# A change to a kernel

A Trainium2 kernel in raw Bass. Each change is traced through the code before it is run; then its result is given, and at the end why.

## The inputs

From the reference program:

~~~python
kernel_name = 'mk_dlrm_tower_d1_rec_r8_e8b203'
~~~

The reference program's inputs, by name, type and shape:

~~~text
dense_ctx: float32 [512, 16]
ids: int32 [512, 48]
tbl_0: float32 [1250, 32]
tbl_1: float32 [125000, 32]
tbl_2: float32 [125000, 32]
tbl_3: float32 [1000, 32]
tbl_4: float32 [125000, 32]
tbl_5: float32 [1000, 32]
tbl_6: float32 [12500, 32]
tbl_7: float32 [1000, 32]
tbl_8: float32 [1250, 32]
tbl_9: float32 [12500, 32]
tbl_10: float32 [1250, 32]
tbl_11: float32 [125000, 32]
tbl_12: float32 [1250, 32]
tbl_13: float32 [1000, 32]
tbl_14: float32 [12500, 32]
tbl_15: float32 [1000, 32]
tbl_16: float32 [1250, 32]
tbl_17: float32 [1000, 32]
tbl_18: float32 [1250, 32]
tbl_19: float32 [1250, 32]
tbl_20: float32 [1250, 32]
tbl_21: float32 [1000, 32]
tbl_22: float32 [12500, 32]
tbl_23: float32 [125000, 32]
tbl_24: float32 [1000, 32]
tbl_25: float32 [12500, 32]
tbl_26: float32 [1000, 32]
tbl_27: float32 [125000, 32]
tbl_28: float32 [1000, 32]
tbl_29: float32 [1000, 32]
tbl_30: float32 [1250, 32]
tbl_31: float32 [12500, 32]
tbl_32: float32 [12500, 32]
tbl_33: float32 [12500, 32]
tbl_34: float32 [1250, 32]
tbl_35: float32 [12500, 32]
tbl_36: float32 [12500, 32]
tbl_37: float32 [1000, 32]
tbl_38: float32 [1250, 32]
tbl_39: float32 [12500, 32]
tbl_40: float32 [1250, 32]
tbl_41: float32 [1250, 32]
tbl_42: float32 [1250, 32]
tbl_43: float32 [1000, 32]
tbl_44: float32 [1250, 32]
tbl_45: float32 [12500, 32]
tbl_46: float32 [12500, 32]
tbl_47: float32 [1250, 32]
W_top1: float32 [208, 512]
b_top1: float32 [512]
W_top2: float32 [512, 256]
b_top2: float32 [256]
W_top3: float32 [256, 1]
L0_rec_W0: float32 [2304, 128]
L0_rec_b0: float32 [128]
L0_rec_W1: float32 [3072, 128]
L0_rec_b1: float32 [128]
~~~

## The kernel

This version passes the check below.

~~~python
import numpy as np
from contextlib import ExitStack
import concourse.bass as bass
from concourse import mybir
F32 = mybir.dt.float32
F32R = mybir.dt.float32r
I32 = mybir.dt.int32
ALU = mybir.AluOpType
ACT = mybir.ActivationFunctionType
AX = mybir.AxisListType
B, F, K, C = 512, 48, 32, 128
HID = C // 2
DENSE = 16
N1, N2 = 512, 256
P = 128
NBLK = B // P
KT = 4
COLS = KT * P
TILES = B * K // COLS
U, V = 8, 16
NA = F // U
NBX, NBY = F // V, HID // V
MIX = NA
SHIFTS = U // 2 + 1
RIGHT = [("x", 1), ("x", 2), ("x", 0), ("x", "mix"), ("y", 0), ("y", 1), ("y", 2), ("y", 3)]
NG, NGX, NGY = len(RIGHT), NBX + 1, NBY
BANKS = 4
assert NGX % BANKS == 0 and NGY % BANKS == 0
PAIRS0 = [((0, 0), (0, 1)), ((0, 1), (2, 3)), ((1, 1), (0, 1)), ((1, 1), (2, 4)), ((2, 3), (0, MIX))]
PAIRS1 = [((NGX + b, NGX + b), (2 * i, 2 * i + 1)) for b in range(NBY) for i in range(NA // 2)]
PAIRS = PAIRS0 + PAIRS1
NP0, NP1, NP = len(PAIRS0), len(PAIRS1), len(PAIRS)
FIRST = [min(j for j in range(NP) if g in PAIRS[j][0]) for g in range(NG)]
LAST = [max(j for j in range(NP) if g in PAIRS[j][0]) for g in range(NG)]
KIND = "PDPNPDPNPDNNPDPNP"
assert len(KIND) == NP
SPLIT = [j for j in range(NP) if KIND[j] != "N"]
NATIVE = [j for j in range(NP) if KIND[j] == "N"]
RING = 6
SLOT = [j % RING for j in range(NP0)] + [j % RING for j in range(NP1)]
assert NP0 <= RING and NP1 % RING == 0
GATHERS_PER_STEP = 7
ROW_BLOCKS = 2
TPB = TILES // NBLK
LEFTS = 3
SP_LOOP_FROM = 5
LOOP_FROM = 5
assert LOOP_FROM % 2 == 1 and TILES % 2 == 0 and (TILES - SP_LOOP_FROM) % LEFTS == 0 and SP_LOOP_FROM >= LEFTS
PE_TRANSPOSE = 1
PE_MIX = 9
PE_RIGHT = [13, 14, 16, 16, 1, 4, 6, 10]
ACT_ROWS = 0
ACT_HIGH_X = 4
ACT_MIX = 10
ACT_RELU0 = 8
ACT_RELU1 = 3
DVE_LOW_Y = 12
DVE_LOW_X = 6
DVE_SUM1 = 4
DVE_SUM0 = 1
DVE_LATE = 2
PICK_RIGHT = {0: 0, 1: 1, 2: 2, 3: 3, "mix": 4}
PICK_MIX = 5
NPICK = 6
def pair_index(s, j):
    if isinstance(s, int):
        if s == 0:
            return j
        if s == TILES:
            return NP * s - NP1 + j - NP0
    return s * NP + (j - NP1)
def count(kinds, s, j):
    n0 = sum(1 for x in range(NP0) if KIND[x] in kinds)
    n1 = sum(1 for x in range(NP0, NP) if KIND[x] in kinds)
    here = sum(1 for x in range(j + 1) if KIND[x] in kinds)
    if isinstance(s, int):
        if s == 0:
            return here
        if s == TILES:
            here -= n0
    return s * (n0 + n1) + (here - n1)
def group_index(s, g):
    if isinstance(s, int):
        if s == 0:
            return g
        if s == TILES:
            return NG * s - NGY + g - NGX
    return s * NG + (g - NGY)
def before(s, j, here):
    at = s if isinstance(s, int) else LOOP_FROM
    x, y = at, j
    while x >= 0:
        y -= 1
        if y < 0:
            x, y = x - 1, NP - 1
        if x >= 0 and present(x, y) and here(y):
            return pair_index(s, j) - (pair_index(at, j) - pair_index(x, y) - 1)
    return None
def present(s, j):
    if isinstance(s, int):
        return 0 <= s <= TILES and not (s == 0 and j >= NP0) and not (s == TILES and j < NP0)
    return True
def steps(engine, step):
    for s in range(-1, LOOP_FROM):
        step(s, s // 2, s % 2)
    with engine.Fori(0, (TILES - 1 - LOOP_FROM) // 2) as i:
        step(i * 2 + LOOP_FROM, i + LOOP_FROM // 2, 1)
        step(i * 2 + LOOP_FROM + 1, i + LOOP_FROM // 2 + 1, 0)
    for s in (TILES - 1, TILES):
        step(s, s // 2, s % 2)
def has(s, lo, hi):
    return not isinstance(s, int) or lo <= s <= hi
def build(nc, ids, dense, tables, w0, b0, w1, b1, wt1, bt1, wt2, bt2, wt3, pick_c, mix_rows_c, factors_c, out):
    with ExitStack() as ctx:
        def sb(name, shape, dt):
            return ctx.enter_context(nc.sbuf_tensor(name, shape, dt))
        def pb(name, shape, dt):
            return ctx.enter_context(nc.psum_tensor(name, shape, dt))
        def sem(name):
            return ctx.enter_context(nc.semaphore(name))
        mix_rows = sb("mix_rows", [P, 2], I32)
        factors = sb("factors", [P, 2], F32)
        idx = sb("idx", [P, NBLK, F], I32)
        rows = sb("rows", [P, F, ROW_BLOCKS * K], F32)
        rows_t = sb("rows_t", [P, KT, P], F32)
        ident = sb("ident", [P, P], F32)
        pick = sb("pick", [P, NPICK, P], F32R)
        xs = sb("xs", [P, COLS], F32R)
        x_full = sb("x_full", [HID, COLS], F32)
        left = sb("left", [P, LEFTS * NA, COLS], F32)
        left_mix = sb("left_mix", [P, COLS], F32)
        y = sb("y", [P, 2, COLS], F32)
        ys = sb("ys", [P, 2, COLS], F32R)
        z = sb("z", [P, 2, COLS], F32)
        prod = sb("prod", [P, RING, 2, COLS], F32)
        prod_hi = sb("prod_hi", [P, RING, 2, COLS], F32R)
        prod_lo = sb("prod_lo", [P, RING, 2, COLS], F32R)
        w_full = sb("w_full", [P, max(1, len(NATIVE)), 2, C], F32)
        w_hi = sb("w_hi", [P, len(SPLIT), 2, C], F32R)
        w_lo = sb("w_lo", [P, len(SPLIT), 2, C], F32R)
        sums0 = sb("sums0", [P, TILES // 2, P], F32)
        sums1 = sb("sums1", [P, TILES // 2, P], F32)
        bias0 = sb("bias0", [P, 1], F32)
        bias1 = sb("bias1", [P, 1], F32)
        top1 = sb("top1", [P, 2, N1], F32)
        top2 = sb("top2", [P, N1 // P, N2], F32)
        top3 = sb("top3", [P, N2 // P], F32)
        tbias1 = sb("tbias1", [P, N1 // P], F32)
        tbias2 = sb("tbias2", [P, N2 // P], F32)
        dense_in = sb("dense_in", [P, NBLK, DENSE], F32)
        h_in = sb("h_in", [P, 2, B], F32)
        h1 = left[:, 0:N1 // P, :]
        h2 = left[:, NA:NA + N2 // P, :]
        y_out = z[0:1, 0, :]
        pick_f = sums1[:, 0:NPICK, :]
        w0_fg = prod[:, 0:3].rearrange("p r e c -> p (r e c)")[:, 0:NA * NBX * C] \
            .rearrange("p (a b c) -> p a b c", a=NA, b=NBX)
        w0_gf = prod[:, 3:6].rearrange("p r e c -> p (r e c)")[:, 0:NA * NBX * C] \
            .rearrange("p (a b c) -> p a b c", a=NA, b=NBX)
        w1_fh = left[:, 0:NA].rearrange("p a c -> p (a c)").rearrange("p (a b c) -> p a b c", a=NA, b=NBY)
        w0_mix = left[:, NA, 0:2 * C].rearrange("p (o c) -> p o c", o=2)
        def weight(j):
            found = []
            for g, a in zip(*PAIRS[j]):
                of, b = RIGHT[g]
                found.append(w0_mix[:, 0, :] if a == MIX else (w0_fg if of == "x" else w1_fh)[:, a, b, :])
            return found
        acc0 = pb("acc0", [P, COLS], F32)
        acc1 = pb("acc1", [P, COLS], F32)
        right = pb("right", [P, BANKS, COLS], F32)
        stage = pb("stage", [P, 2, COLS], F32)
        ids_in = sem("ids_in")
        gathered = [sem(f"gathered{m}") for m in range(NBLK)]
        x_stored = sem("x_stored")
        x_saved = sem("x_saved")
        left_in = sem("left_in")
        w0_in = sem("w0_in")
        w1_in = sem("w1_in")
        mix_in = sem("mix_in")
        mix_w_in = sem("mix_w_in")
        factors_in = sem("factors_in")
        pick_in = sem("pick_in")
        small_in = sem("small_in")
        dense_inn = sem("dense_inn")
        consts = sem("consts")
        picks = sem("picks")
        pad0 = sem("pad0")
        w_sum = sem("w_sum")
        w_his = sem("w_his")
        w_los = sem("w_los")
        dense_t = sem("dense_t")
        dense_c = sem("dense_c")
        zeroed = sem("zeroed")
        tile_in = sem("tile_in")
        rows_t_ready = sem("rows_t_ready")
        transposed = sem("transposed")
        x_hi = sem("x_hi")
        x_lo = sem("x_lo")
        mix_made = sem("mix_made")
        mix_ready = sem("mix_ready")
        right_ready = sem("right_ready")
        multiplied = sem("multiplied")
        hi_ready = sem("hi_ready")
        lo_by_dve = sem("lo_by_dve")
        lo_by_pool = sem("lo_by_pool")
        contracted = sem("contracted")
        y_ready = sem("y_ready")
        y_hi = sem("y_hi")
        y_lo = sem("y_lo")
        z_ready = sem("z_ready")
        summed0 = sem("summed0")
        summed1 = sem("summed1")
        h_ready = sem("h_ready")
        top_mm = sem("top_mm")
        top_act = sem("top_act")
        stored = sem("stored")
        block = ctx.enter_context(nc.Block())
        x_dram = nc.dram_tensor("x_dram", (LEFTS, F, COLS), F32, kind="Internal").ap()
        W0_DMAS = 2 * sum(2 * b + 1 for b in range(NBX))
        W1_DMAS = NA * NBY
        @block.sync
        def _(sp):
            sp.dma_start(idx[:], ids.rearrange("(m p) f -> p m f", p=P)).then_inc(ids_in, 16)
            sp.dma_start(mix_rows[:], mix_rows_c).then_inc(mix_in, 16)
            sp.dma_start(factors[:], factors_c).then_inc(factors_in, 16)
            sp.dma_start(pick_f, pick_c).then_inc(pick_in, 16)
            sp.dma_start(dense_in[:], dense.rearrange("(m p) d -> p m d", p=P)).then_inc(dense_inn, 16)
            for b in range(NBX):
                for a in range(2 * b + 1):
                    sp.dma_start(w0_fg[:, a, b, :], w0.rearrange("(a u b v) c -> a b v u c", a=NA, u=U, b=NBX)[a, b]) \
                        .then_inc(w0_in, 16)
                    sp.dma_start(w0_gf[:, a, b, :], w0.rearrange("(b v a u) c -> a b v u c", b=NBX, v=V, a=NA)[a, b]) \
                        .then_inc(w0_in, 16)
            sp.dma_start(bias0[:], b0.rearrange("(p o) -> p o", o=1)).then_inc(small_in, 16)
            sp.dma_start(bias1[:], b1.rearrange("(p o) -> p o", o=1)).then_inc(small_in, 16)
            sp.dma_start(tbias1[:], bt1.rearrange("(p n) -> p n", p=P)).then_inc(small_in, 16)
            sp.dma_start(tbias2[:], bt2.rearrange("(p n) -> p n", p=P)).then_inc(small_in, 16)
            sp.dma_start(top3[:], wt3.rearrange("(p n) o -> p (n o)", p=P)).then_inc(small_in, 16)
            sp.dma_start(top2[:], wt2.rearrange("(p n) c -> p n c", p=P)).then_inc(small_in, 16)
            sp.dma_start(top1[:, 1, :], wt1[HID:HID + P, :]).then_inc(small_in, 16)
            sp.wait_ge(zeroed, 1)
            sp.dma_start(top1[HID:P, 0, :], wt1[0:HID, :]).then_inc(small_in, 16)
            sp.dma_start(top1[0:DENSE, 0, :], wt1[HID + P:HID + P + DENSE, :]).then_inc(small_in, 16)
            def save_and_copy(tile, slot, first=False):
                sp.wait_ge(x_stored, tile(1, 1))
                sp.dma_start(x_dram[slot], x_full[0:F, :]).then_inc(x_saved, 16)
                sp.wait_ge(x_saved, tile(16, 16))
                if first:
                    sp.wait_ge(left_in, 16 * NA)
                for a in range(NA):
                    sp.dma_start(left[:, slot * NA + a, :],
                                 x_dram[slot, U * a:U * (a + 1), :].unsqueeze(0).broadcast_to([V, U, COLS])) \
                        .then_inc(left_in, 16)
            for t in range(SP_LOOP_FROM):
                save_and_copy(lambda a, b, t=t: a * t + b, t % LEFTS, t == 1)
            with sp.Fori(0, (TILES - SP_LOOP_FROM) // LEFTS) as i:
                for n in range(LEFTS):
                    save_and_copy(lambda a, b, n=n: i * (a * LEFTS) + (a * (SP_LOOP_FROM + n) + b),
                                  (SP_LOOP_FROM + n) % LEFTS)
            sp.wait_ge(top_act, 3)
            sp.dma_start(out.rearrange("b o -> o b"), y_out).then_inc(stored, 16)
            sp.wait_ge(stored, 16)
        @block.gpsimd
        def _(pool):
            def gather(m, f):
                nc.gpsimd.indirect_dma_start(
                    rows[:, f, m % ROW_BLOCKS * K:(m % ROW_BLOCKS + 1) * K], None, tables[f],
                    bass.IndirectOffsetOnAxis(ap=idx[:, m, f:f + 1], axis=0)).then_inc(gathered[m], 16)
            pool.wait_ge(ids_in, 16)
            nc.gpsimd.memset(ident[:], 0.0).then_inc(consts, 1)
            pool.wait_ge(consts, 1)
            nc.gpsimd.affine_select(out=ident[:], in_=ident[:], compare_op=ALU.not_equal, fill=1.0, base=0,
                                    pattern=[[-1, P]], channel_multiplier=1).then_inc(consts, 1)
            pool.wait_ge(mix_in, 16)
            for f in range(F):
                gather(0, f)
                if f in (8, 9):
                    nc.gpsimd.indirect_dma_start(
                        w0_mix[:, f - 8, :], None, w0,
                        bass.IndirectOffsetOnAxis(ap=mix_rows[:, f - 8:f - 7], axis=0)).then_inc(mix_w_in, 16)
            def step(s, gathers=()):
                pairs = [j for j in range(NP) if KIND[j] == "P" and present(s, j)]
                gathers = list(gathers)
                for j in pairs:
                    for m, f in gathers[:1]:
                        gather(m, f)
                    gathers = gathers[1:]
                    pool.wait_ge(hi_ready, count("DP", s, j))
                    nc.gpsimd.tensor_tensor(prod_lo[:, SLOT[j]], prod[:, SLOT[j]],
                                            prod_hi[:, SLOT[j]].bitcast(F32), ALU.subtract) \
                        .then_inc(lo_by_pool, 1)
                for m, f in gathers:
                    gather(m, f)
            def admit():
                pool.sem_inc(tile_in, 1)
            pool.wait_ge(gathered[0], 16 * F)
            for t in range(TPB):
                admit()
            queue = [(m, f) for m in range(1, NBLK) for f in range(F)]
            last_gather_step = (NBLK - 1) * TPB
            for s in range(last_gather_step):
                m = s // TPB + 1
                mine = [q for q in queue if q[0] == m][:GATHERS_PER_STEP]
                queue = [q for q in queue if q not in mine]
                if mine and mine[0][1] == 0 and m >= ROW_BLOCKS:
                    pool.wait_ge(rows_t_ready, (m - ROW_BLOCKS + 1) * TPB)
                step(s, mine)
                if s % TPB == TPB - 2:
                    pool.wait_ge(gathered[m], 16 * F)
                    for t in range(TPB):
                        admit()
            assert not queue
            with pool.Fori(last_gather_step, TILES) as s:
                step(s)
            step(TILES)
        @block.tensor
        def _(pe):
            pe.wait_ge(consts, 2)
            pe.wait_ge(dense_inn, 16)
            for m in range(NBLK):
                last = nc.tensor.transpose(acc0[0:DENSE, m * P:(m + 1) * P], dense_in[:, m, :], ident[:])
            last.then_inc(dense_t, 1)
            pe.wait_ge(picks, 1)
            pe.wait_ge(w_his, 1)
            pe.wait_ge(w_los, 1)
            pe.wait_ge(dense_c, 1)
            def transpose(t):
                pe.wait_ge(rows_t_ready, t + 1)
                if has(t, 1, TILES):
                    pe.wait_ge(x_stored, t)
                    pe.wait_ge(x_hi, t)
                    pe.wait_ge(x_lo, t)
                for k in range(KT):
                    last = nc.tensor.transpose(stage[:, 0, k * P:(k + 1) * P], rows_t[:, k, :], ident[:])
                last.then_inc(transposed, 1)
            def make_mix(t):
                pe.wait_ge(x_hi, t + 1)
                pe.wait_ge(x_lo, t + 1)
                if has(t, 1, TILES):
                    pe.wait_ge(mix_ready, t)
                nc.tensor.matmul(stage[:, 1, :], pick[:, PICK_MIX, :], xs[:], start=True, stop=True) \
                    .then_inc(mix_made, 1)
            def make_right(s, par, g):
                done = before(s, FIRST[g], lambda j: any(x != g and (x - g) % BANKS == 0 for x in PAIRS[j][0]))
                if done is not None:
                    pe.wait_ge(multiplied, done)
                if g == NGX:
                    pe.wait_ge(y_hi, s)
                    pe.wait_ge(y_lo, s)
                src = xs[:] if g < NGX else ys[:, (par + 1) % 2, :]
                nc.tensor.matmul(right[:, g % BANKS, :], pick[:, PICK_RIGHT[RIGHT[g][1]], :], src,
                                 start=True, stop=True).then_inc(right_ready, 1)
            def contract(s, j):
                layer = int(j >= NP0)
                acc = (acc0, acc1)[layer][:]
                first, final = (j == 0, j == NP0 - 1) if layer == 0 else (j == NP0, j == NP - 1)
                if j == 0 and has(s, 1, TILES):
                    pe.wait_ge(y_ready, s)
                    pe.wait_ge(y_hi, s)
                if j == NP0 and has(s, 2, TILES):
                    pe.wait_ge(z_ready, s - 1)
                slot = SLOT[j]
                if KIND[j] == "N":
                    pe.wait_ge(multiplied, pair_index(s, j) + 1)
                    n = NATIVE.index(j)
                    for e in range(2):
                        last = nc.tensor.matmul(acc, w_full[:, n, e, :], prod[:, slot, e, :],
                                                start=(first and e == 0), stop=(final and e == 1))
                else:
                    n = SPLIT.index(j)
                    pe.wait_ge(hi_ready, count("DP", s, j))
                    for e in range(2):
                        nc.tensor.matmul(acc, w_hi[:, n, e, :], prod_hi[:, slot, e, :],
                                         start=(first and e == 0), stop=False)
                        nc.tensor.matmul(acc, w_lo[:, n, e, :], prod_hi[:, slot, e, :], start=False, stop=False)
                    if KIND[j] == "D":
                        pe.wait_ge(lo_by_dve, count("D", s, j))
                    else:
                        pe.wait_ge(lo_by_pool, count("P", s, j))
                    for e in range(2):
                        last = nc.tensor.matmul(acc, w_hi[:, n, e, :], prod_lo[:, slot, e, :],
                                                start=False, stop=(final and e == 1))
                last.then_inc(contracted, 1)
            def step(s, half, par):
                for j in range(NP):
                    for ahead in (0, 1):
                        t = s + ahead
                        if not has(t, 0, TILES - 1):
                            continue
                        here = j + NP * (1 - ahead)
                        if PE_TRANSPOSE == here and has(t, 2, TILES):
                            transpose(t)
                        if PE_MIX == here and has(t, 1, TILES):
                            make_mix(t)
                        for g in range(NGX):
                            if PE_RIGHT[g] == here and has(t, 1, TILES):
                                make_right(t, (par + ahead) % 2, g)
                    for g in range(NGX, NG):
                        if PE_RIGHT[g] == j and has(s, 1, TILES):
                            make_right(s, par, g)
                    if present(s, j):
                        contract(s, j)
            transpose(0)
            make_mix(0)
            for g in range(NGX):
                make_right(0, 0, g)
            transpose(1)
            steps(pe, step)
            pe.wait_ge(small_in, 16 * 9)
            pe.wait_ge(h_ready, 3)
            banks = [acc0[:], acc1[:], stage[:, 0, :], stage[:, 1, :]]
            for n in range(N1 // P):
                for c in range(2):
                    last = nc.tensor.matmul(banks[n], top1[:, c, :].rearrange("p (m n) -> p n m", m=P)[:, n, :],
                                            h_in[:, c, :], start=(c == 0), stop=(c == 1))
            last.then_inc(top_mm, 1)
            pe.wait_ge(top_act, 1)
            for n in range(N2 // P):
                for c in range(N1 // P):
                    last = nc.tensor.matmul(right[:, n, :],
                                            top2[:, c, :].rearrange("p (m n) -> p n m", m=P)[:, n, :],
                                            h1[:, c, :], start=(c == 0), stop=(c == N1 // P - 1))
            last.then_inc(top_mm, 1)
            pe.wait_ge(top_act, 2)
            for c in range(N2 // P):
                last = nc.tensor.matmul(right[0:1, 2, :], top3[:, c:c + 1], h2[:, c, :],
                                        start=(c == 0), stop=(c == N2 // P - 1))
            last.then_inc(top_mm, 1)
        @block.vector
        def _(dve):
            nc.vector.memset(rows_t[:], 0.0).then_inc(pad0, 1)
            nc.vector.memset(top1[:, 0, :], 0.0)
            nc.vector.memset(h_in[:, 0, :], 0.0).then_inc(zeroed, 1)
            dve.wait_ge(pick_in, 16)
            nc.vector.tensor_copy(pick[:], pick_f).then_inc(picks, 1)
            dve.wait_ge(zeroed, 1)
            dve.wait_ge(dense_t, 1)
            nc.vector.tensor_copy(h_in[0:DENSE, 0, :], acc0[0:DENSE, :]).then_inc(dense_c, 1)
            dve.wait_ge(w0_in, 16 * W0_DMAS)
            for b in range(NBX):
                nc.vector.tensor_tensor(w0_fg[:, 0:2 * b + 1, b, :], w0_fg[:, 0:2 * b + 1, b, :],
                                        w0_gf[:, 0:2 * b + 1, b, :], ALU.add).then_inc(w_sum, 1)
            dve.wait_ge(mix_w_in, 32)
            nc.vector.tensor_tensor(w0_mix[:, 0, :], w0_mix[:, 0, :], w0_mix[:, 1, :], ALU.add).then_inc(w_sum, 1)
            dve.wait_ge(factors_in, 16)
            dve.wait_ge(w_sum, NBX + 1)
            for b in range(NBX):
                nc.vector.tensor_scalar(w0_fg[:, 2 * b, b, :], w0_fg[:, 2 * b, b, :], factors[:, 0:1], None,
                                        ALU.mult).then_inc(w_sum, 1)
            nc.vector.tensor_scalar(w0_mix[:, 0, :], w0_mix[:, 0, :], factors[:, 1:2], None, ALU.mult) \
                .then_inc(w_sum, 1)
            dve.wait_ge(w_his, 1)
            dve.wait_ge(w1_in, 16 * W1_DMAS)
            for n, j in enumerate(SPLIT):
                for e, w in enumerate(weight(j)):
                    last = nc.vector.tensor_tensor(w_lo[:, n, e, :], w, w_hi[:, n, e, :].bitcast(F32),
                                                   ALU.subtract)
            last.then_inc(w_los, 1)
            def low_x(t):
                dve.wait_ge(x_stored, t + 1)
                dve.wait_ge(x_hi, t + 1)
                nc.vector.tensor_tensor(xs[HID:P, :], x_full[:], xs[0:HID, :].bitcast(F32),
                                        ALU.subtract).then_inc(x_lo, 1)
            def low_y(s, par):
                dve.wait_ge(y_hi, s + 1)
                dve.wait_ge(y_ready, s + 1)
                nc.vector.tensor_tensor(ys[HID:P, par, :], y[0:HID, par, :], ys[0:HID, par, :].bitcast(F32),
                                        ALU.subtract).then_inc(y_lo, 1)
            def multiply(s, lb, j):
                g, a = PAIRS[j]
                if j in FIRST:
                    dve.wait_ge(right_ready, group_index(s, max(g)) + 1)
                if j == 0:
                    dve.wait_ge(left_in, 16 * NA * (s + 1))
                if MIX in a:
                    dve.wait_ge(mix_ready, s + 1)
                free = before(s, j, lambda x: SLOT[x] == SLOT[j])
                if free is not None:
                    dve.wait_ge(contracted, free)
                if MIX in a:
                    for e in range(2):
                        last = nc.vector.tensor_tensor(
                            prod[:, SLOT[j], e, :], right[:, g[e] % BANKS, :],
                            left_mix[:] if a[e] == MIX else one(left, lb[0] * NA + a[e]), ALU.mult)
                    last.then_inc(multiplied, 1)
                    return
                x = g[0] % BANKS
                if g[0] == g[1]:
                    r = right[:, x, :].unsqueeze(1).broadcast_to([P, 2, COLS])
                else:
                    r = right[:, x:x + 2, :]
                two = left[:, bass.ds(lb[j >= NP0] * NA + a[0], 2, a[1] - a[0]), :]
                nc.vector.tensor_tensor(prod[:, SLOT[j]], r, two, ALU.mult).then_inc(multiplied, 1)
            def one(tensor, n):
                return tensor[:, bass.ds(n, 1), :].rearrange("p o c -> p (o c)")
            def low(s, j):
                dve.wait_ge(hi_ready, count("DP", s, j))
                nc.vector.tensor_tensor(prod_lo[:, SLOT[j]], prod[:, SLOT[j]],
                                        prod_hi[:, SLOT[j]].bitcast(F32), ALU.subtract).then_inc(lo_by_dve, 1)
            def sum_over_k(src, dst):
                return nc.vector.tensor_reduce(dst, src.rearrange("p t (k b) -> p b (t k)", k=KT), AX.X, ALU.add)
            def sum0(s, half):
                dve.wait_ge(y_ready, s)
                sum_over_k(y[HID:P], sums0[HID:P, bass.ds(half - 1, 1), :].rearrange("p o b -> p (o b)")) \
                    .then_inc(summed0, 1)
            def sum1(s, half):
                dve.wait_ge(z_ready, s - 1)
                sum_over_k(z[:], sums1[:, bass.ds(half - 1, 1), :].rearrange("p o b -> p (o b)")) \
                    .then_inc(summed1, 1)
            def step(s, half, par):
                late = []
                lb = (s % LEFTS, (s + LEFTS - 1) % LEFTS)
                for j in range(NP):
                    if present(s, j):
                        multiply(s, lb, j)
                    while late and (late[0] <= j - DVE_LATE or not present(s, j)):
                        low(s, late.pop(0))
                    if present(s, j) and KIND[j] == "D":
                        late.append(j)
                    if j == DVE_SUM0 and par == 0 and has(s, 2, TILES):
                        sum0(s, half)
                    if j == DVE_SUM1 and par == 1 and has(s, 3, TILES):
                        sum1(s, half)
                    if j == DVE_LOW_Y and has(s, 0, TILES - 1):
                        low_y(s, par)
                    if j == DVE_LOW_X and has(s, 1, TILES - 2):
                        low_x(s + 1)
                while late:
                    low(s, late.pop(0))
            low_x(0)
            low_x(1)
            steps(dve, step)
            per = TILES // 2 // NBLK
            dve.wait_ge(summed0, TILES // 2)
            dve.wait_ge(dense_c, 1)
            nc.vector.tensor_reduce(h_in[HID:P, 0, :].rearrange("p (m b) -> p m b", m=NBLK),
                                    sums0[HID:P].rearrange("p (m t) b -> p m b t", t=per),
                                    AX.X, ALU.add).then_inc(h_ready, 1)
            sum1(TILES + 1, TILES // 2)
            dve.wait_ge(summed1, TILES // 2)
            nc.vector.tensor_reduce(h_in[:, 1, :].rearrange("p (m b) -> p m b", m=NBLK),
                                    sums1[:].rearrange("p (m t) b -> p m b t", t=per),
                                    AX.X, ALU.add).then_inc(h_ready, 2)
        @block.scalar
        def _(act):
            for b in range(NBY):
                for a in range(NA):
                    act.dma_start(w1_fh[:, a, b, :], w1.rearrange("(a u b v) c -> a b v u c", a=NA, u=U, b=NBY)[a, b]) \
                        .then_inc(w1_in, 16)
            act.wait_ge(w_sum, 2 * (NBX + 1))
            act.wait_ge(w1_in, 16 * W1_DMAS)
            for j in range(NP):
                for e, w in enumerate(weight(j)):
                    if j in NATIVE:
                        last = nc.scalar.copy(w_full[:, NATIVE.index(j), e, :], w)
                    else:
                        last = nc.scalar.copy(w_hi[:, SPLIT.index(j), e, :], w)
            last.then_inc(w_his, 1)
            act.wait_ge(pad0, 1)
            act.wait_ge(small_in, 16 * 9)
            act.wait_ge(w_los, 1)
            def take_rows(t):
                act.wait_ge(tile_in, t + 1)
                if has(t, 1, TILES):
                    act.wait_ge(transposed, t)
                nc.scalar.copy(rows_t[:, :, 0:F],
                               rows[:, :, bass.ds(t % (ROW_BLOCKS * TPB) * KT, KT)].rearrange("p f k -> p k f")) \
                    .then_inc(rows_t_ready, 1)
            def high_x(t):
                act.wait_ge(transposed, t + 1)
                if has(t, 1, TILES):
                    act.wait_ge(right_ready, group_index(t - 1, NGX - 1) + 1)
                nc.scalar.copy(xs[0:HID, :], stage[0:HID, 0, :]).then_inc(x_hi, 1)
                if has(t, 1, TILES):
                    act.wait_ge(x_saved, 16 * t)
                nc.scalar.copy(x_full[:], stage[0:HID, 0, :]).then_inc(x_stored, 1)
            def store_mix(t):
                act.wait_ge(mix_made, t + 1)
                if has(t, 1, TILES):
                    act.wait_ge(multiplied, pair_index(t - 1, NP0 - 1) + 1)
                nc.scalar.copy(left_mix[:], stage[:, 1, :]).then_inc(mix_ready, 1)
            def high(s, j):
                act.wait_ge(multiplied, pair_index(s, j) + 1)
                nc.scalar.copy(prod_hi[:, SLOT[j]], prod[:, SLOT[j]]).then_inc(hi_ready, 1)
            def relu0(s, half, par):
                act.wait_ge(contracted, pair_index(s, NP0 - 1) + 1)
                if has(s, 2, TILES):
                    act.wait_ge(summed0, half)
                    act.wait_ge(right_ready, group_index(s - 1, NG - 1) + 1)
                    act.wait_ge(y_lo, s - 1)
                nc.scalar.activation(ys[0:HID, par, :], acc0[0:HID, :], ACT.Relu, bias=bias0[0:HID]) \
                    .then_inc(y_hi, 1)
                nc.scalar.activation(y[:, par, :], acc0[:], ACT.Relu, bias=bias0[:]).then_inc(y_ready, 1)
            def relu1(s, half, par):
                act.wait_ge(contracted, pair_index(s - 1, NP - 1) + 1)
                if has(s, 4, TILES + 1):
                    act.wait_ge(summed1, half - 1)
                nc.scalar.activation(z[:, par, :], acc1[:], ACT.Relu, bias=bias1[:]).then_inc(z_ready, 1)
            def step(s, half, par):
                for j in range(NP):
                    if KIND[j] != "N" and present(s, j):
                        high(s, j)
                    if j == ACT_RELU1 and has(s, 2, TILES):
                        relu1(s, half, par)
                    if j == ACT_RELU0 and has(s, 0, TILES - 1):
                        relu0(s, half, par)
                    for ahead in (0, 1):
                        t = s + ahead
                        if not has(t, 0, TILES - 1):
                            continue
                        here = j + NP * (1 - ahead)
                        if ACT_ROWS == here and has(t, 2, TILES):
                            take_rows(t)
                        if ACT_HIGH_X == here and has(t, 2, TILES):
                            high_x(t)
                        if ACT_MIX == here:
                            store_mix(t)
            for t in (0, 1):
                take_rows(t)
                high_x(t)
            steps(act, step)
            relu1(TILES + 1, (TILES + 1) // 2, (TILES + 1) % 2)
            banks = [acc0[:], acc1[:], stage[:, 0, :], stage[:, 1, :]]
            act.wait_ge(top_mm, 1)
            for n in range(N1 // P):
                last = nc.scalar.activation(h1[:, n, :], banks[n], ACT.Relu, bias=tbias1[:, n:n + 1])
            last.then_inc(top_act, 1)
            act.wait_ge(top_mm, 2)
            for n in range(N2 // P):
                last = nc.scalar.activation(h2[:, n, :], right[:, n, :], ACT.Relu, bias=tbias2[:, n:n + 1])
            last.then_inc(top_act, 1)
            act.wait_ge(top_mm, 3)
            nc.scalar.copy(y_out, right[0:1, 2, :]).then_inc(top_act, 1)
def constants():
    picks = np.zeros((P, NPICK, P), np.float32)
    mix_rows = np.zeros((P, 2), np.int32)
    factors = np.ones((P, 2), np.float32)
    def set_pick(n, p, feature):
        picks[feature, n, p] = picks[HID + feature, n, p] = 1.0
    for p in range(P):
        for b in range(NBY):
            set_pick(PICK_RIGHT[b], p, V * b + p // U)
        d, i, block = p // (U * NBX), p // NBX % U, p % NBX
        if d < SHIFTS:
            f, g = V * block + U + i, V * block + U + (i + d) % U
            set_pick(PICK_MIX, p, f)
            set_pick(PICK_RIGHT["mix"], p, g)
            mix_rows[p] = f * F + g, g * F + f
            factors[p, 1] = 0.5 if d in (0, U // 2) else 1.0
        factors[p, 0] = 0.5 if p // U < U else 1.0
    return picks, mix_rows, factors
def kernel(**inputs):
    import concourse.bacc as bacc
    from concourse.bass_utils import run_bass_kernel_spmd
    nc = bacc.Bacc("TRN2", target_bir_lowering=False, num_devices=1)
    arrays = {}
    def put(name, a=None):
        a = np.ascontiguousarray(inputs[name] if a is None else a)
        arrays["in_" + name] = a
        return nc.dram_tensor("in_" + name, a.shape, mybir.dt.from_np(a.dtype), kind="ExternalInput").ap()
    out = nc.dram_tensor("out_y", (B, 1), F32, kind="ExternalOutput").ap()
    tables = [put(f"tbl_{f}") for f in range(F)]
    picks, mix_rows, factors = constants()
    build(nc, put("ids"), put("dense_ctx"), tables, put("L0_rec_W0"), put("L0_rec_b0"), put("L0_rec_W1"),
          put("L0_rec_b1"), put("W_top1"), put("b_top1"), put("W_top2"), put("b_top2"), put("W_top3"),
          put("picks", picks), put("mix_rows", mix_rows), put("factors", factors), out)
    r = run_bass_kernel_spmd(nc, [arrays], core_ids=[0])
    return r.results[0]["out_y"]
~~~

## The check

Each version is built for the chip and then run in the instruction-level simulator with its race detector on. The run must end, and the outputs must be finite and agree with the reference within bounds. A version can fail by a data race, a semaphore race, a deadlock, NaN or inf, wrong values, a read of memory that it has not written, or a refusal by the build. The simulator fills memory that was never written with NaN and refuses most reads of bytes that still belong to an earlier tile. The race detector takes semaphore waits and drains, with what follows from them, as order. Queue order serves between TensorE's matmuls and transposes, except in the row-tile case below; on another engine it does not order a compute instruction's write after an earlier compute instruction's read, whatever the distance. It also counts as data races, when nothing orders them, two engines on one PSUM bank and 32-partition quadrant, reads included; two matmuls from different row tiles of one tiling mode into one bank and quadrant; and two Pool instructions in which different Q7 cores both read or both write the same 16 partitions, the cores being counted from each operand's start partition. A wait on an engine's compute instruction covers its earlier compute instructions. Most reads of SBUF or PSUM bytes last written under another tensor's name are refused, padding included.

## Change 1, to the kernel above

~~~diff
--- before.py
+++ after.py
@@ -22,6 +22,8 @@
 NBX, NBY = F // V, HID // V
 MIX = NA
 SHIFTS = U // 2 + 1
+MIX_RUNS = [(d * U * NBX + i * NBX, n, V // 2 + i, V // 2 + (i + d) % U)
+            for d in range(SHIFTS) for i, n in ((0, U - d), (U - d, d)) if n]
 RIGHT = [("x", 1), ("x", 2), ("x", 0), ("x", "mix"), ("y", 0), ("y", 1), ("y", 2), ("y", 3)]
 NG, NGX, NGY = len(RIGHT), NBX + 1, NBY
 BANKS = 4
@@ -59,6 +61,7 @@
 DVE_SUM1 = 4
 DVE_SUM0 = 1
 DVE_LATE = 2
+PE_RIGHT_TILE_1 = [3, 3, 4, 5]
 PICK_RIGHT = {0: 0, 1: 1, 2: 2, 3: 3, "mix": 4}
 PICK_MIX = 5
 NPICK = 6
@@ -110,7 +113,7 @@
         step(s, s // 2, s % 2)
 def has(s, lo, hi):
     return not isinstance(s, int) or lo <= s <= hi
-def build(nc, ids, dense, tables, w0, b0, w1, b1, wt1, bt1, wt2, bt2, wt3, pick_c, mix_rows_c, factors_c, out):
+def build(nc, ids, dense, tables, w0, b0, w1, b1, wt1, bt1, wt2, bt2, wt3, pick_c, factors_c, out):
     with ExitStack() as ctx:
         def sb(name, shape, dt):
             return ctx.enter_context(nc.sbuf_tensor(name, shape, dt))
@@ -118,7 +121,6 @@
             return ctx.enter_context(nc.psum_tensor(name, shape, dt))
         def sem(name):
             return ctx.enter_context(nc.semaphore(name))
-        mix_rows = sb("mix_rows", [P, 2], I32)
         factors = sb("factors", [P, 2], F32)
         idx = sb("idx", [P, NBLK, F], I32)
         rows = sb("rows", [P, F, ROW_BLOCKS * K], F32)
@@ -176,7 +178,7 @@
         left_in = sem("left_in")
         w0_in = sem("w0_in")
         w1_in = sem("w1_in")
-        mix_in = sem("mix_in")
+        mix_zero = sem("mix_zero")
         mix_w_in = sem("mix_w_in")
         factors_in = sem("factors_in")
         pick_in = sem("pick_in")
@@ -221,7 +223,6 @@
         @block.sync
         def _(sp):
             sp.dma_start(idx[:], ids.rearrange("(m p) f -> p m f", p=P)).then_inc(ids_in, 16)
-            sp.dma_start(mix_rows[:], mix_rows_c).then_inc(mix_in, 16)
             sp.dma_start(factors[:], factors_c).then_inc(factors_in, 16)
             sp.dma_start(pick_f, pick_c).then_inc(pick_in, 16)
             sp.dma_start(dense_in[:], dense.rearrange("(m p) d -> p m d", p=P)).then_inc(dense_inn, 16)
@@ -271,13 +272,8 @@
             pool.wait_ge(consts, 1)
             nc.gpsimd.affine_select(out=ident[:], in_=ident[:], compare_op=ALU.not_equal, fill=1.0, base=0,
                                     pattern=[[-1, P]], channel_multiplier=1).then_inc(consts, 1)
-            pool.wait_ge(mix_in, 16)
             for f in range(F):
                 gather(0, f)
-                if f in (8, 9):
-                    nc.gpsimd.indirect_dma_start(
-                        w0_mix[:, f - 8, :], None, w0,
-                        bass.IndirectOffsetOnAxis(ap=mix_rows[:, f - 8:f - 7], axis=0)).then_inc(mix_w_in, 16)
             def step(s, gathers=()):
                 pairs = [j for j in range(NP) if KIND[j] == "P" and present(s, j)]
                 gathers = list(gathers)
@@ -342,6 +338,8 @@
                     .then_inc(mix_made, 1)
             def make_right(s, par, g):
                 done = before(s, FIRST[g], lambda j: any(x != g and (x - g) % BANKS == 0 for x in PAIRS[j][0]))
+                if isinstance(s, int) and s == 1 and g < NGX:
+                    done = LAST[g] + 1
                 if done is not None:
                     pe.wait_ge(multiplied, done)
                 if g == NGX:
@@ -393,7 +391,8 @@
                         if PE_MIX == here and has(t, 1, TILES):
                             make_mix(t)
                         for g in range(NGX):
-                            if PE_RIGHT[g] == here and has(t, 1, TILES):
+                            place = PE_RIGHT_TILE_1[g] if isinstance(t, int) and t == 1 else PE_RIGHT[g]
+                            if place == here and has(t, 1, TILES):
                                 make_right(t, (par + ahead) % 2, g)
                     for g in range(NGX, NG):
                         if PE_RIGHT[g] == j and has(s, 1, TILES):
@@ -428,6 +427,7 @@
             last.then_inc(top_mm, 1)
         @block.vector
         def _(dve):
+            nc.vector.memset(w0_mix, 0.0).then_inc(mix_zero, 1)
             nc.vector.memset(rows_t[:], 0.0).then_inc(pad0, 1)
             nc.vector.memset(top1[:, 0, :], 0.0)
             nc.vector.memset(h_in[:, 0, :], 0.0).then_inc(zeroed, 1)
@@ -440,7 +440,7 @@
             for b in range(NBX):
                 nc.vector.tensor_tensor(w0_fg[:, 0:2 * b + 1, b, :], w0_fg[:, 0:2 * b + 1, b, :],
                                         w0_gf[:, 0:2 * b + 1, b, :], ALU.add).then_inc(w_sum, 1)
-            dve.wait_ge(mix_w_in, 32)
+            dve.wait_ge(mix_w_in, 16 * 2 * len(MIX_RUNS))
             nc.vector.tensor_tensor(w0_mix[:, 0, :], w0_mix[:, 0, :], w0_mix[:, 1, :], ALU.add).then_inc(w_sum, 1)
             dve.wait_ge(factors_in, 16)
             dve.wait_ge(w_sum, NBX + 1)
@@ -547,6 +547,13 @@
                 for a in range(NA):
                     act.dma_start(w1_fh[:, a, b, :], w1.rearrange("(a u b v) c -> a b v u c", a=NA, u=U, b=NBY)[a, b]) \
                         .then_inc(w1_in, 16)
+            act.wait_ge(mix_zero, 1)
+            for o in range(2):
+                for p, n, f, g in MIX_RUNS:
+                    row = (f * F + g, g * F + f)[o]
+                    act.dma_start(w0_mix[p:p + NBX * n, o, :],
+                                  bass.AP(w0.tensor, w0.offset + row * C,
+                                          [[(F + 1) * C, n], [V * (F + 1) * C, NBX], [1, C]])).then_inc(mix_w_in, 16)
             act.wait_ge(w_sum, 2 * (NBX + 1))
             act.wait_ge(w1_in, 16 * W1_DMAS)
             for j in range(NP):
@@ -633,7 +640,6 @@
             nc.scalar.copy(y_out, right[0:1, 2, :]).then_inc(top_act, 1)
 def constants():
     picks = np.zeros((P, NPICK, P), np.float32)
-    mix_rows = np.zeros((P, 2), np.int32)
     factors = np.ones((P, 2), np.float32)
     def set_pick(n, p, feature):
         picks[feature, n, p] = picks[HID + feature, n, p] = 1.0
@@ -645,10 +651,9 @@
             f, g = V * block + U + i, V * block + U + (i + d) % U
             set_pick(PICK_MIX, p, f)
             set_pick(PICK_RIGHT["mix"], p, g)
-            mix_rows[p] = f * F + g, g * F + f
             factors[p, 1] = 0.5 if d in (0, U // 2) else 1.0
         factors[p, 0] = 0.5 if p // U < U else 1.0
-    return picks, mix_rows, factors
+    return picks, factors
 def kernel(**inputs):
     import concourse.bacc as bacc
     from concourse.bass_utils import run_bass_kernel_spmd
@@ -660,9 +665,9 @@
         return nc.dram_tensor("in_" + name, a.shape, mybir.dt.from_np(a.dtype), kind="ExternalInput").ap()
     out = nc.dram_tensor("out_y", (B, 1), F32, kind="ExternalOutput").ap()
     tables = [put(f"tbl_{f}") for f in range(F)]
-    picks, mix_rows, factors = constants()
+    picks, factors = constants()
     build(nc, put("ids"), put("dense_ctx"), tables, put("L0_rec_W0"), put("L0_rec_b0"), put("L0_rec_W1"),
           put("L0_rec_b1"), put("W_top1"), put("b_top1"), put("W_top2"), put("b_top2"), put("W_top3"),
-          put("picks", picks), put("mix_rows", mix_rows), put("factors", factors), out)
+          put("picks", picks), put("factors", factors), out)
     r = run_bass_kernel_spmd(nc, [arrays], core_ids=[0])
     return r.results[0]["out_y"]
~~~

### Trace

1. Hunks in order.
- `MIX_RUNS` is new: tuples (partition, n, f, g) with U=8, V=16, NBX=3, SHIFTS=5.
- `PE_RIGHT_TILE_1 = [3, 3, 4, 5]` is new.
- `mix_rows` (SBUF tensor, input, constant and load) and semaphore `mix_in` go; `mix_zero` comes.
- Pool loses its wait on `mix_in` and two indirect DMAs into `w0_mix`.
- `make_right` gets `done = LAST[g] + 1` for tile 1, g < 4 (PSUM banks 0 to 3 of `right`), and those matmuls move to other places in step 0.
- Vector memsets `w0_mix`; its wait on `mix_w_in` becomes 16·2·len(MIX_RUNS).
- The Activation queue waits for `mix_zero` and issues the DMAs from `w0`.
- `constants` and `kernel` drop `mix_rows`.

2. Do the runs name the same rows as before? The old partition p = 24d + 3i + block had f = 16·block+8+i and g = 16·block+8+(i+d)%8. The new runs are d=0: (0,8,8,8), with n=0 dropped; d=1: (24,7,8,9), (45,1,15,8); d=2: (48,6,8,10), (66,2,14,8); d=3: (72,5,8,11), (87,3,13,8); d=4: (96,4,8,12), (108,4,12,8). That is nine runs. Stepping i adds 1 to both f and g, so the row f·48+g grows by 49, which is `(F + 1) * C` elements. Stepping block adds 16 to both, which is `V * (F + 1) * C`. Source order (i, block, c) matches partition p+3i+block. The swapped row g·F+f has the same steps. Values are equal.

3. Bounds of the source: the largest f and g are 8+7+32=47, giving row 2303, the last of 2304. In d=4, run two, f=12+3+32=47 and g=8+3+32=43. It stays inside.

4. Destination `w0_mix[p:p+NBX*n, o, :]` is [3n,128] against a source [n,3,128]. The existing load puts [16,8,128] into the [128,128] slice `w0_fg[:, a, b, :]`, the same kind of split, with equal element counts. The last dim is contiguous on both sides, and the destination pattern steps single partitions. Nothing printed suggests a refusal.

5. Partitions 120 to 127 are in no run. Who writes them? `nc.vector.memset(w0_mix, 0.0)` covers all 128 partitions of left[:, 6, 0:256]. Before, they held row 0, multiplied by zero picks. Zero weight times zero product leaves the sum alike, and no NaN remains.

6. Memset against the DMAs on partitions 0 to 119: `act.wait_ge(mix_zero, 1)` precedes them. The eighteen DMAs have disjoint partition ranges per `o`, and `o` separates columns. The w1 loads touch left[:, 0:6] only, so the memset does not meet them.

7. Count: 18 DMAs × 16 = 288, and the wait is 16·2·9 = 288. Only the full total is awaited, so no partial mixture of completions can satisfy it.

8. Could start-up cycle? Activation issues 24 w1 DMAs, waits on `mix_zero` (Vector's first instruction), issues the mix DMAs, then waits `w_sum` ≥ 8. Vector needs `mix_w_in` before its fourth `w_sum`, and those DMAs are ahead of Activation's wait. `w0_in` comes from SP and `dense_t` from PE, neither needing the mix rows. No cycle.

9. Reuse of left slot 6 for tile 1: SP waits `x_stored` ≥ 2, and Activation stores x only after `w_los`, by when Vector's weight reads are over. Activation's own weight copies are earlier on its queue. Ordered.

10. Pool's removed wait guarded only `mix_rows`; the gathers read `idx`, guarded by `ids_in`. The pool loop loses nothing else.

11. PE positions. For t=1, ahead=1, s=0, `here` = j, so g=0 and 1 are made at j=3, g=2 at j=4 and g=3 at j=5. At s=1, ahead=0, `here` is 17 or more, so there is no second issue. In the hardware loop t is not an int and `PE_RIGHT` is used. The order 0,1,2,3 stands, and `right_ready` still counts 5,6,7,8.

12. Are tile 0's readers of the banks done? Pairs 0 to 4 read groups (0,0), (0,1), (1,1), (1,1), (2,3). LAST = 1,3,4,4, so the waits on `multiplied` are 2,4,5,5. Bank 0 is last read by pair 1, bank 1 by pair 3, banks 2 and 3 by pair 4, whose second instruction carries the increment. No Vector read remains on the bank being written.

13. Is `xs` of tile 1 there? Formerly `make_mix(1)` at j=9 waited for `x_hi` ≥ 2 and `x_lo` ≥ 2 before the matmuls at 13 to 16. Now they precede it, and `make_right` waits only on `multiplied`. Vector runs `low_x(0)`, `low_x(1)` ahead of `steps(dve, step)`, so `multiplied` ≥ 2 covers `low_x(1)`, which itself waited `x_hi` ≥ 2. Both halves of `xs` are therefore ordered before the first matmul of tile 1.

14. The opposite direction: `high_x(2)` waits `right_ready` ≥ group_index(1,3)+1 = 8, which used to imply `make_mix(1)` had read `xs`. Now count 8 arrives at j=5, before `make_mix(1)` at j=9. Could tile 2 overwrite `xs` early? `high_x(2)` also has `act.wait_ge(transposed, t + 1)` = 3, signalled by `transpose(2)` at s=1, j=1, after `make_mix(1)` in PE order. The Trainium skill's TensorE page says MATMULs complete in program order. The lower half waits for `x_hi` ≥ 3 in `low_x(2)`. This closes.

15. Do the new PE waits block? At j=3 PE wants `multiplied` ≥ 4. Vector's pairs 0 to 3 need tile 0's rights, `left_in`, and no `contracted`, since slots 0 to 4 are fresh. At j=4 it wants 5; pair 4 needs `mix_ready` ≥ 1, given by Activation in step -1 from `make_mix(0)`. Vector's `low(0,1)` in between needs `hi_ready` ≥ 2, from Activation copies of products only. None needs a later PE instruction.

16. Tile 1's consumers: `multiply(1, 0)` waits `right_ready` ≥ 5. Group 4 at s=1, j=1 waits for tile 1's last group 0 multiply, as before. `make_mix(1)` writes stage bank 1 after `mix_ready` ≥ 1. Activation's `store_mix(1)` in step 0 waits `mix_made` ≥ 2, which PE gives after tile 0's contractions, unhindered.

17. Weighing: no fault was found. The riskiest new access is the early read of `xs` by tile 1's matmuls, with the overwrite by `high_x(2)`; `low_x(1)` ahead of `steps(dve, step)` and the `transposed` wait close them. What remains is the builder's acceptance of the hand-built `bass.AP`. The forecast is that the version passes.

Verdict before the run: it passes the check (chance of passing: 91 in 100).

### Result

The version passed the check.

## Why change 1 passed

A near version deadlocked:

~~~text
DeadlockException: Deadlock detected!
simulate(): machine quiescent with 19 timeline(s) still parked — deadlock:
  Core 0: ACT waits for DVE, DVE waits for PE, PE waits for ACT.
  The program has branches, so an instruction said to be still to come may never run.
  Core 0: ACT is stuck at I-3449 (TensorCopy, kernel.py:589): multiplied (Sem133) is 5 and must be >= 6. DVE I-2636 (TensorTensor, kernel.py:491) would add 1, but comes 1 instruction after I-2635, where DVE is stuck; 130 more instructions would add to it.
  Core 0: DVE is stuck at I-2635 (EventSemaphore, just before
~~~

From that version to this one:

~~~diff
--- before.py
+++ after.py
@@ -339,4 +339,6 @@
             def make_right(s, par, g):
                 done = before(s, FIRST[g], lambda j: any(x != g and (x - g) % BANKS == 0 for x in PAIRS[j][0]))
+                if isinstance(s, int) and s == 1 and g < NGX:
+                    done = LAST[g] + 1
                 if done is not None:
                     pe.wait_ge(multiplied, done)
@@ -390,5 +392,5 @@
                             make_mix(t)
                         for g in range(NGX):
-                            place = NP + PE_RIGHT_TILE_1[g] if isinstance(t, int) and t == 1 else PE_RIGHT[g]
+                            place = PE_RIGHT_TILE_1[g] if isinstance(t, int) and t == 1 else PE_RIGHT[g]
                             if place == here and has(t, 1, TILES):
                                 make_right(t, (par + ahead) % 2, g)
~~~

The delicate place is where tile 1's first four right-hand matmuls are issued. In step 1, Vector's `multiply(1, 0)` waits for `right_ready` ≥ group_index(1,0)+1 = 5. Activation's `high(1, 0)` waits for `multiplied` ≥ pair_index(1,0)+1 = 6. PE's `contract(1, 0)` waits for `hi_ready`. The rule comes from the code: group 0 of tile 1 must be issued before `contract(1, 0)`.

The near version's `NP + PE_RIGHT_TILE_1[g]` gives 20, 20, 21, 22. These match only with `ahead` = 0, at j=3 to 5 of step 1, behind that contraction. The message shows the cycle: ACT stuck with `multiplied` at 5, needing 6, then DVE, PE and ACT again. The message is cut off before naming the semaphore of DVE's wait, which is likely `right_ready`.

Without `NP +` the matmuls fall at j=3, 3, 4, 5 of step 0. For groups 0 to 2 that is before tile 0's last pairs have been contracted (group 3, at j=5, comes after `contract(0, 4)`), and for tile 1 `before(...)` returns None for all four groups. `done = LAST[g] + 1` supplies waits of 2, 4, 5, 5, the last tile 0 reads of banks 0 to 3. Bank 2 needs it at j=4: pair 4 reads it, and PE has contracted only pairs 0 to 3. The early placement without this line was not run. In the starting kernel, places 13 to 16 came after all five tile 0 contractions.

On a chip. No chip run of this version is shown, and a pass in the simulator leaves that open.

The trace in hindsight. The forecast was right. Steps 11, 12 and 15 decided it: the matmuls of tile 1 fall at j=3, 3, 4, 5 of step 0, the waits are 2, 4, 5, 5, and nothing Vector needs for those counts comes from a later PE instruction. Step 12 did not say that `before(...)` gives None here, so the added lines are the sole wait on tile 0's readers in `make_right`. The result settles the one doubt left open in step 17, the builder's acceptance of the hand-built `bass.AP`, and it agrees with the equal row values of steps 2 to 4.

To carry over. When a producer matmul moves to another place in a software-pipelined step, check that it is issued before the first instruction on its own queue that depends on its consumers. Then check that an explicit wait covers the previous tile's last reader of each bank it overwrites.
